# A change to a kernel

A Trainium2 kernel in Tile for eight cores. Each change is traced through the code before it is run; then its result is given, and at the end why.

## The inputs

From the reference program:

~~~python
kernel_name = 'mk_metaformer_d1_conv_nchw1024_r2_adc235'
~~~

The reference program's inputs, by name, type and shape, before any split over the cores:

~~~text
x: bfloat16 [4, 512, 24, 24]
L0_conv_global_token: bfloat16 [1, 1, 128]
L0_conv_in_proj_w: bfloat16 [512, 128]
L0_conv_conv_w: bfloat16 [256, 4]
L0_conv_conv_b: bfloat16 [256]
L0_conv_x_proj_w: bfloat16 [40, 256]
L0_conv_dt_proj_w: bfloat16 [256, 8]
L0_conv_dt_proj_b: bfloat16 [256]
L0_conv_A_log: bfloat16 [256, 16]
L0_conv_D: bfloat16 [256]
L0_conv_out_proj_w: bfloat16 [128, 256]
L0_ffn_memory_tokens: bfloat16 [256, 128, 512]
L0_ffn_memory_router: bfloat16 [512, 256]
~~~

## The kernel

This version passes the check below.

~~~python
import numpy as np
import concourse.bass as bass
from concourse import mybir
DT = mybir.dt
ACT = mybir.ActivationFunctionType
OP = mybir.AluOpType
F32, BF, F16, U32, I32 = DT.float32, DT.bfloat16, DT.float16, DT.uint32, DT.int32
UNITS = [384, 480, 480, 480, 480]
CHUNKS = [(0, 0, 384), (1, 0, 480), (2, 0, 480), (3, 0, 480), (4, 0, 288), (4, 288, 192)]
NST = 16
HW = 576
LOOK = 10
DVE_HC = set(range(92, 96))
LAG = 3
def input_shard_spec():
    batch = ("core_a", "core_b")
    return {
        "x": (batch, None, None, None),
        "L0_conv_dt_proj_w": ("hbm", None),
        "L0_conv_dt_proj_b": ("hbm",),
        "L0_conv_A_log": ("hbm", None),
        "L0_conv_D": ("hbm",),
        "L0_conv_out_proj_w": (None, "hbm"),
    }
def kernel(tc, ins, outs):
    nc = tc.nc
    x = ins["x"]
    out = outs[0]
    NU, NCH = len(UNITS), len(CHUNKS)
    ut0 = [sum(UNITS[:i]) for i in range(NU)]
    uhw0 = [t // 4 for t in ut0]
    unhw = [t // 4 for t in UNITS]
    cL = [c[2] for c in CHUNKS]
    nhw = [c // 4 for c in cL]
    hw0 = [sum(nhw[:i]) for i in range(NCH)]
    n8 = [n // 8 for n in nhw]
    groups = [list(range(8))]
    from contextlib import ExitStack
    es = ExitStack()
    with es:
        def sb(name, bufs=1):
            return es.enter_context(tc.tile_pool(name=name, bufs=bufs))
        cst = sb("cst")
        wk2 = sb("wk2", 2)
        wk3 = sb("wk3", 3)
        wk4 = sb("wk4", 4)
        whc = sb("whc", LAG + 3)
        ps = es.enter_context(tc.tile_pool(name="ps", bufs=1, space=bass.MemoryType.PSUM))
        psd = es.enter_context(tc.tile_pool(name="psd", bufs=3, space=bass.MemoryType.PSUM))
        def misc(shape, name):
            return ps.tile(shape, F32, name=name, tag="misc", bufs=4)
        def py_tile(shape):
            return ps.tile(shape, F32, name="py", tag="py", bufs=1)
        rcv0 = cst.tile([128, 8, 4], F32, name="rcv0")
        snd1 = [cst.tile([128, 8, 4 * n8[i]], BF, name=f"snd1_{i}") for i in range(NCH)]
        rcv1 = [cst.tile([128, 8, 4 * n8[i]], BF, name=f"rcv1_{i}") for i in range(NCH)]
        res = [cst.tile([128, 16, nhw[i]], BF, name=f"res_{i}") for i in range(NCH)]
        snd2 = [cst.tile([128, 16, n8[i]], BF, name=f"snd2_{i}") for i in range(NCH)]
        rcv3 = cst.tile([128, 8, 256], BF, name="rcv3")
        cdram = [nc.dram_tensor(f"c_scr{i}", [NST, UNITS[i]], BF) for i in range(NU)]
        shared = [rcv0[:], rcv3[:]] + [t[:] for t in rcv1] + [t[:] for t in res]
        cc = es.enter_context(tc.collective(replica_groups=groups, shared_outs=shared, sems=2 + 2 * NCH))
        s_e0, s_e3 = cc.sems[0], cc.sems[1]
        s_e1 = cc.sems[2:2 + NCH]
        s_e2 = cc.sems[2 + NCH:2 + 2 * NCH]
        es.enter_context(tc.manual_schedule())
        xv = x[0].rearrange("(c r) h w -> c r (h w)", r=4)
        xt = cst.tile([128, 4, HW], BF, name="xt")
        alog = cst.tile([128, NST], BF, name="alog")
        nc.scalar.dma_start(out=alog[:], in_=ins["L0_conv_A_log"][:, :])
        nc.sync.dma_start(out=xt[:, :, 0:unhw[0]], in_=xv[:, :, 0:unhw[0]])
        w_all = cst.tile([128, 4, 128], BF, name="w_all")
        nc.sync.dma_start(out=w_all[:], in_=ins["L0_conv_in_proj_w"][:, :].rearrange("(b e) d -> e b d", b=4))
        cw_all = cst.tile([128, 2, 4], BF, name="cw_all")
        nc.sync.dma_start(out=cw_all[:], in_=ins["L0_conv_conv_w"][:, :].rearrange("(b e) k -> e b k", b=2))
        cb_all = cst.tile([128, 2, 1], BF, name="cb_all")
        nc.sync.dma_start(out=cb_all[:], in_=ins["L0_conv_conv_b"][:].rearrange("(b e o) -> e b o", b=2, o=1))
        tok = cst.tile([128, 1], BF, name="tok")
        nc.sync.dma_start(out=tok[:], in_=ins["L0_conv_global_token"][0].rearrange("o d -> d o"))
        xw_all = cst.tile([40, 2, 128], BF, name="xw_all")
        nc.sync.dma_start(out=xw_all[:], in_=ins["L0_conv_x_proj_w"][:, :].rearrange("j (b e) -> j b e", b=2))
        dtw = cst.tile([128, 8], BF, name="dtw")
        nc.sync.dma_start(out=dtw[:], in_=ins["L0_conv_dt_proj_w"][:, :])
        dtb = cst.tile([128, 1], BF, name="dtb")
        nc.sync.dma_start(out=dtb[:], in_=ins["L0_conv_dt_proj_b"][:].unsqueeze(1))
        nc.sync.dma_start(out=xt[:, :, unhw[0]:HW], in_=xv[:, :, unhw[0]:HW])
        dD = cst.tile([128, 1], BF, name="dD")
        nc.sync.dma_start(out=dD[:], in_=ins["L0_conv_D"][:].unsqueeze(1))
        wo = cst.tile([128, 128], BF, name="wo")
        nc.sync.dma_start(out=wo[:], in_=ins["L0_conv_out_proj_w"][:, :])
        mk = np.ones((8, 128, 2), np.float32)
        for s in range(8):
            for ci in range(2):
                for j in range(n8[ci]):
                    if 1 <= hw0[ci] + s * n8[ci] + j <= 128:
                        mk[s, [b * n8[ci] + j for b in range(4)], ci] = 0.0
        rtr = cst.tile([128, 4, 256], BF, name="rtr")
        nc.sync.dma_start(out=rtr[:], in_=ins["L0_ffn_memory_router"][:, :].rearrange("(c r) m -> c r m", r=4))
        pid = nc.sync.partition_id()
        r64 = nc.sync.snap((pid % 2) * 64)
        lnmask = cst.tile([128, 2], F32, name="lnmask")
        nc.sync.dma_start(out=lnmask[:], in_=nc.inline_tensor(mk, "k_mk")[bass.ds(pid, 1)].rearrange("o k c -> (o k) c"))
        ident = cst.tile([128, 128], BF, name="ident")
        nc.gpsimd.memset(ident[:], 1.0)
        nc.gpsimd.affine_select(
            out=ident[:], in_=ident[:], pattern=[[-1, 128]], compare_op=OP.is_equal, fill=0.0, base=0, channel_multiplier=1
        )
        cM1 = cst.tile([128, 128], F16, name="cM1")
        nc.vector.memset(cM1[:], -1.0 / 512)
        cM1w = cst.tile([128, 512], F16, name="cM1w")
        nc.vector.memset(cM1w[:], 0.0)
        ones512 = cst.tile([128, 1], BF, name="ones512")
        nc.vector.memset(ones512[:], 1.0 / 512)
        vpid = nc.vector.partition_id()
        vhalf = nc.vector.snap(vpid % 2)
        vother = nc.vector.snap((vpid + 1) % 2)
        vbatch = nc.vector.snap(vpid // 2)
        xn = cst.tile([128, 4 + 2304], F16, name="xn")
        nc.vector.memset(xn[:, 0:3], 0.0)
        hst = cst.tile([128, NST, 484], BF, name="hst")
        dAr = cst.tile([128, LOOK + 2, 481], F32, name="dAr")
        nc.vector.memset(dAr[:, :, 0:1], 0.0)
        uT = [cst.tile([128, 2, 514], F16, name=f"u{k}") for k in range(3)]
        dtuT = [cst.tile([128, 514], BF, name=f"dtu{k}") for k in range(2)]
        pads = [cst.tile([128, 4, 4, 128], BF, name=f"pad{k}") for k in range(2)]
        nc.gpsimd.memset(pads[0][:], 0.0)
        for t_ in uT:
            nc.gpsimd.memset(t_[:, :, 480:514], 0.0)
        for t_ in dtuT:
            nc.gpsimd.memset(t_[:, 480:514], 0.0)
        cM0 = cst.tile([128, 128], F16, name="cM0")
        nc.vector.tensor_scalar(out=cM0[:], in0=ident[:], scalar1=-1.0 / 512, scalar2=None, op0=OP.add)
        id16 = cst.tile([128, 128], F32, name="id16")
        nc.vector.tensor_scalar(out=id16[:], in0=ident[:], scalar1=1.0 / 16, scalar2=None, op0=OP.mult)
        halfid = cst.tile([128, 128], BF, name="halfid")
        nc.vector.tensor_scalar(out=halfid[:], in0=ident[:], scalar1=0.5, scalar2=None, op0=OP.mult)
        mask64 = cst.tile([128, 64], BF, name="mask64")
        nc.vector.tensor_tensor(mask64[:], ident[:, 0:64], ident[:, 64:128], op=OP.add)
        m32 = cst.tile([128, 32], BF, name="m32")
        nc.vector.tensor_tensor(m32[:], mask64[:, 0:32], mask64[:, 32:64], op=OP.add)
        mask32 = cst.tile([128, 32, 16], BF, name="mask32")
        nc.vector.tensor_copy(mask32[:], m32[:].unsqueeze(2).to_broadcast([128, 32, 16]))
        nc.gpsimd.memset(pads[1][:], 0.0)
        onesf = cst.tile([128, 128], F32, name="onesf")
        nc.gpsimd.memset(onesf[:], 1.0 / 512)
        one1 = cst.tile([1, 64], F32, name="one1")
        nc.gpsimd.memset(one1[:], 1.0)
        warm = cst.tile([128, 1], F32, name="warm")
        nc.scalar.activation(warm[:], ones512[:], ACT.Exp)
        ex0 = cst.tile([128, NST], F32, name="ex0")
        nc.scalar.activation(ex0[:], alog[:], ACT.Exp)
        nc.scalar.activation(warm[:], ones512[:], ACT.Silu)
        def spin(k):
            pw = misc([128, 512], "spin")
            for _ in range(k):
                nc.tensor.matmul(pw[:], cM1[:], cM1w[:], start=True, stop=True)
        st = {}
        epsT = cst.tile([128, 2], F32, name="epsT")
        nc.gpsimd.memset(epsT[:, 0:1], 1e-6)
        nc.gpsimd.memset(epsT[:, 1:2], 1e-5)
        def rsqrt16_pool(v, c, n, nm):
            a = wk3.tile([n, 1], F32, name=f"a_{nm}")
            y = wk3.tile([n, 3], F32, name=f"y_{nm}")
            b = wk3.tile([n, 2], F32, name=f"b_{nm}")
            nc.scalar.activation(a[:], v, ACT.Identity, bias=epsT[0:n, c:c + 1])
            yield 2
            nc.gpsimd.tensor_scalar(
                out=y[:, 0:1].bitcast(I32), in0=a[:].bitcast(I32), scalar1=-0.5, scalar2=float(0x5F3759DF), op0=OP.mult, op1=OP.add
            )
            yield 1
            for k, c_ in ((0, 3.0), (1, 12.0)):
                nc.gpsimd.tensor_scalar(out=b[:, k:k + 1], in0=y[:, k:k + 1], scalar1=y[:, k:k + 1], scalar2=a[:], op0=OP.mult, op1=OP.mult)
                yield 1
                nc.gpsimd.tensor_scalar(
                    out=y[:, k + 1:k + 2], in0=b[:, k:k + 1], scalar1=c_, scalar2=y[:, k:k + 1], op0=OP.subtract, op1=OP.mult
                )
                yield 1 + k
            return y[:, 2:3]
        def rsqrt16(v, eps, n, nm):
            a = wk3.tile([n, 1], F32, name=f"a_{nm}")
            y = wk3.tile([n, 3], F32, name=f"y_{nm}")
            b = wk3.tile([n, 2], F32, name=f"b_{nm}")
            nc.vector.tensor_scalar(out=a[:], in0=v, scalar1=eps, scalar2=None, op0=OP.add)
            yield 1
            nc.vector.tensor_scalar(
                out=y[:, 0:1].bitcast(I32), in0=a[:].bitcast(I32), scalar1=-0.5, scalar2=float(0x5F3759DF), op0=OP.mult, op1=OP.add
            )
            for k, c in ((0, 3.0), (1, 12.0)):
                yield 1
                nc.vector.scalar_tensor_tensor(out=b[:, k:k + 1], in0=y[:, k:k + 1], scalar=a[:], in1=y[:, k:k + 1], op0=OP.mult, op1=OP.mult)
                yield 1
                nc.vector.scalar_tensor_tensor(out=y[:, k + 1:k + 2], in0=b[:, k:k + 1], scalar=c, in1=y[:, k:k + 1], op0=OP.subtract, op1=OP.mult)
            return y[:, 2:3]
        def ln_in(j):
            n, h0_ = unhw[j], uhw0[j]
            pc = misc([128, 4, n], "pc")
            for r in range(4):
                for q in range(4):
                    nc.tensor.matmul(pc[:, r, :], (cM0 if q == r else cM1)[:], xt[:, q, h0_:h0_ + n], start=(q == 0), stop=(q == 3))
            yield 1
            sq = wk2.tile([128, 4, n], BF, name="sq")
            nc.scalar.activation(sq[:], pc[:], ACT.Square)
            if j > 1:
                pcs = wk2.tile([128, 4, n], F16, name="pcs")
                nc.scalar.activation(pcs[:], pc[:], ACT.Copy)
                pc = pcs
            yield 1
            pv = misc([128, 1 + n], "pv")
            for r in range(4):
                nc.tensor.matmul(pv[0:n, 0:1], sq[:, r, :], ones512[:], start=(r == 0), stop=(r == 3))
            yield 1 if j > 1 else 2
            if j < 2:
                y = yield from rsqrt16(pv[0:n, 0:1], 1e-6, n, "in")
                yield 1
            else:
                y = yield from rsqrt16_pool(pv[0:n, 0:1], 0, n, "in")
            nc.tensor.matmul(pv[:, 1:1 + n], y.to_broadcast([n, 128]), id16[0:n, 0:n], start=True, stop=True)
            yield 1
            rsb = wk2.tile([128, n], F32, name="rsb")
            nc.scalar.activation(rsb[:], pv[:, 1:1 + n], ACT.Copy)
            yield 2
            xo = xn[:, 4 + ut0[j]:4 + ut0[j] + UNITS[j]].rearrange("p (h q w s) -> p q s h w", q=2, w=24, s=2)
            pcv = pc[:].rearrange("p (q s) (h w) -> p q s h w", q=2, w=24)
            rsv = rsb[:].rearrange("p (h w) -> p h w", w=24)
            for q in range(2):
                for s in range(2):
                    nc.vector.tensor_tensor(xo[:, q, s], pcv[:, q, s], rsv, op=OP.mult)
        def in_proj(j):
            L = UNITS[j]
            o = 1 if j == 0 else 0
            lo = 0 if j == 0 else ut0[j] + 1
            Lc = L + o
            u = uT[j % 3]
            st[j] = dict(u=u, o=o, Lc=Lc)
            pus = []
            for b in range(2):
                pu = misc([128, Lc], "pu")
                for k in range(4):
                    nc.tensor.matmul(pu[:], wk[:, b, k, :], xn[:, lo + k:lo + k + Lc], start=(k == 0), stop=(k == 3))
                    if k == 1 and j > 1:
                        yield 1
                pus.append(pu)
                yield 1
                if j > 1:
                    continue
                nc.scalar.activation(u[:, b, 0:Lc], pu[:], ACT.Silu, bias=cbf[:, b:b + 1])
            if j > 1:
                st["hold"] = True
                for b, pu in enumerate(pus):
                    nc.scalar.activation(u[:, b, 0:Lc], pu[:], ACT.Silu, bias=cbf[:, b:b + 1])
        def z_of(j):
            L = UNITS[j]
            pz = misc([128, L], "pz")
            nc.tensor.matmul(pz[:], wzT[:], xn[:, 4 + ut0[j]:4 + ut0[j] + L], start=True, stop=True)
            yield 1
            g = wk3.tile([128, L], BF, name="g")
            nc.scalar.activation(g[:], pz[:], ACT.Silu)
            st[j]["g"] = g
        def dt_of(j):
            u, Lc = st[j]["u"], st[j]["Lc"]
            pd = misc([128, Lc], "pd")
            for b in range(2):
                nc.tensor.matmul(pd[:], wdt[:, b, :], u[:, b, 0:Lc], start=(b == 0), stop=(b == 1))
            yield 1
            dtt = wk4.tile([128, Lc], F32, name="dtt")
            nc.scalar.activation(dtt[:], pd[:], ACT.Softplus, bias=dtbf[:])
            st[j]["dt"] = dtt
        def c_of(j, eng):
            L, u, o = UNITS[j], st[j]["u"], st[j]["o"]
            pC = misc([16, L], "pC")
            for b in range(2):
                nc.tensor.matmul(pC[:], xwT[:, b, 24:40], u[:, b, o:o + L], start=(b == 0), stop=(b == 1))
            yield 1
            cs_ = wk2.tile([16, L], BF, name="c_sb")
            if eng is nc.vector:
                eng.tensor_copy(cs_[:], pC[:])
            else:
                eng.activation(cs_[:], pC[:], ACT.Copy)
            nc.sync.dma_start(out=cdram[j][:, :], in_=cs_[:])
            crep = wk2.tile([128, NST, L], BF, name="crep")
            for k in range(4):
                nc.sync.dma_start(
                    out=crep[:, 4 * k:4 * k + 4, :].rearrange("p n t -> p (n t)"),
                    in_=cdram[j][4 * k:4 * k + 4, :].rearrange("n t -> (n t)").unsqueeze(0).to_broadcast([128, 4 * L]),
                )
            st[j]["crep"] = crep
        def b_of(j, eng):
            L, u, o = UNITS[j], st[j]["u"], st[j]["o"]
            nb = (L + 127) // 128
            pB = misc([128, nb, 16], "pB")
            for k in range(nb):
                cs = slice(o + 128 * k, o + 128 * k + 128)
                for b in range(2):
                    nc.tensor.matmul(pB[:, k, :], u[:, b, cs], xwT[:, b, 8:24], start=(b == 0), stop=(b == 1))
            yield 1
            bT = wk2.tile([128, nb, 16], BF, name="bT")
            if eng is nc.vector:
                eng.tensor_copy(bT[:], pB[:])
            else:
                eng.activation(bT[:], pB[:], ACT.Copy)
            yield 2
            Bd = wk2.tile([128, nb, 32, 16], BF, name="Bd")
            st[j]["Bd"] = Bd
            for k in range(0, nb, 2):
                kk = min(2, nb - k)
                nc.vector.tensor_tensor(
                    Bd[:, k:k + kk],
                    mask32[:].unsqueeze(1).to_broadcast([128, kk, 32, 16]),
                    bT[:, k:k + kk, :].unsqueeze(2).to_broadcast([128, kk, 32, 16]),
                    op=OP.mult,
                )
                yield 1
        def dtu_of(j, eng):
            L, u, o, Lc, dtt = UNITS[j], st[j]["u"], st[j]["o"], st[j]["Lc"], st[j]["dt"]
            nb = (L + 127) // 128
            dtu = dtuT[j % 2]
            eng.tensor_tensor(dtu[:, 0:Lc], dtt[:], u[:, 0, 0:Lc], op=OP.mult)
            yield 2
            pad = pads[j % 2]
            halves = (nc.vector, nc.scalar) if j == 0 else (nc.scalar,)
            pTs = []
            for e_ in halves:
                pT = misc([128, nb, 128], "pT")
                for k in range(nb):
                    nc.tensor.matmul(pT[:, k, :], dtu[:, o + 128 * k:o + 128 * k + 128], ident[:], start=True, stop=True)
                pTs.append(pT)
            yield 1
            for a in range(4):
                rows = slice(32 * a, 32 * a + 32)
                e_, pT = halves[a % len(halves)], pTs[a % len(halves)]
                if e_ is nc.scalar:
                    nc.scalar.activation(pad[rows, 0:nb, a, :], pT[rows], ACT.Copy)
                else:
                    e_.tensor_copy(pad[rows, 0:nb, a, :], pT[rows])
            st[j]["pad"] = pad
        dAs, pbs, hcs = {}, {}, {}
        def decay(g):
            i, n = divmod(g, NST)
            j, off, L = CHUNKS[i]
            o = st[j]["o"] + off
            dA = dAr[:, g % (LOOK + 2), 0:L + 1]
            nc.scalar.activation(dA[:, 1:L + 1], st[j]["dt"][:, o:o + L], ACT.Exp, scale=Aneg[:, n:n + 1])
            dAs[g] = dA
        def inject(g):
            i, n = divmod(g, NST)
            j, off, L = CHUNKS[i]
            pb = psd.tile([128, 1 + L], F32, name="pb")
            pad, Bd = st[j]["pad"], st[j]["Bd"]
            for q in range(L // 32):
                k, a = divmod(q + off // 32, 4)
                nc.tensor.matmul(pb[:, 1 + 32 * q:33 + 32 * q], pad[:, k, a, :], Bd[:, k, :, n], start=True, stop=True)
            nc.tensor.matmul(pb[:, 0:1], ident[:], st["h"][n], start=True, stop=True)
            pbs[g] = pb
        def scan(g):
            i, n = divmod(g, NST)
            j, off, L = CHUNKS[i]
            nc.vector.tensor_tensor_scan(hst[:, n, 1:L + 2], dAs.pop(g), pbs.pop(g)[:], 0.0, op0=OP.mult, op1=OP.add)
            h = hst[:, n, 2:L + 2]
            st["h"][n] = hst[:, n, L + 1:L + 2]
            hc = whc.tile([128, L], BF, name="hc")
            eng = nc.vector if g in DVE_HC else nc.gpsimd
            eng.tensor_tensor(hc[:], h, st[j]["crep"][:, n, off:off + L], op=OP.mult)
            hcs[g] = hc
        def readout(g):
            i, n = divmod(g, NST)
            j, off, L = CHUNKS[i]
            if n == 0:
                st["py", i] = py_tile([128, L])
                o = st[j]["o"] + off
                nc.tensor.matmul(st["py", i][:], diagD[:], st[j]["u"][:, 0, o:o + L], start=True, stop=False)
            nc.tensor.matmul(st["py", i][:], ident[:], hcs.pop(g)[:], start=False, stop=(n == NST - 1))
        def finish_chunk(i):
            j, off, L = CHUNKS[i]
            n = nhw[i]
            yg = wk2.tile([128, L], BF, name="yg")
            nc.vector.tensor_tensor(yg[:], st["py", i][:], st[j]["g"][:, off:off + L], op=OP.mult)
            yield 1
            po = misc([128, 4, n], "po")
            ygv = yg[:].rearrange("p (h q w s) -> p q s h w", q=2, w=24, s=2)
            for r in range(4):
                nc.tensor.matmul(po[:, r, :], woT[:], ygv[:, r // 2, r % 2], start=True, stop=False)
                nc.tensor.matmul(po[:, r, :], halfid[:], xt[:, r, hw0[i]:hw0[i] + n], start=False, stop=True)
            yield 1
            pov = po[:].rearrange("p r (s j) -> p s r j", s=8)
            nc.scalar.activation(snd1[i][:].rearrange("p s (r j) -> p s r j", r=4), pov, ACT.Copy)
            yield 1
            inc = cc.remote_dma_broadcast_einops(rcv1[i][:], snd1[i][:], remote_sem=s_e1[i], rearrange="R p S f -> S p R f")
            if i == 0:
                e0 = cst.tile([128, 4], F32, name="e0")
                nc.scalar.activation(e0[:], po[:, :, 0], ACT.Copy)
                yield 1
                inc0 = cc.remote_dma_broadcast_einops(rcv0[:], e0[:], remote_sem=s_e0, repeat="R p f -> S p R f")
            if i == NCH - 2:
                yield 3
            yield 3
            cc.wait_inc(s_e1[i], inc, acquire=[rcv1[i][:]])
            if i == 0:
                cc.wait_inc(s_e0, inc0, acquire=[rcv0[:]])
            m = n8[i]
            k = 4 * m
            last = i == NCH - 1
            rv = rcv1[i][:].rearrange("p (b e) f -> p b e f", e=2)
            if last:
                t = wk2.tile([128, 4, k], BF, name="t2")
                nc.vector.tensor_tensor(t[:], rv[:, :, 0], rv[:, :, 1], op=OP.add)
            def centered():
                pc = misc([128, 4, 4, m], "pc2")
                for r in range(4):
                    for q in range(4):
                        for e in range(2):
                            nc.tensor.matmul(
                                pc[:, r], (cM0 if q == r else cM1)[:], rv[:, :, e, q * m:(q + 1) * m],
                                start=(q == 0 and e == 0), stop=(q == 3 and e == 1),
                            )
                return pc[:].rearrange("p r b j -> p r (b j)")
            pc = centered()
            yield 1
            sq = wk2.tile([128, 4, k], BF, name="sq2")
            nc.scalar.activation(sq[:], pc, ACT.Square)
            yield 1 if i > 3 else 2
            pv = misc([128, 1 + k], "pv2")
            for r in range(4):
                nc.tensor.matmul(pv[0:k, 0:1], sq[:, r], ones512[:], start=(r == 0), stop=(r == 3))
            yield 1
            if last:
                y = yield from rsqrt16(pv[0:k, 0:1], 1e-5, k, "out")
            else:
                y = yield from rsqrt16_pool(pv[0:k, 0:1], 1, k, "out")
            if i < 2:
                ym = wk2.tile([k, 1], F32, name="ym")
                nc.gpsimd.tensor_tensor(ym[:], y, lnmask[0:k, i:i + 1], op=OP.mult)
                y = ym[:]
                yield 1
            if i < 2:
                pc = centered()
            nc.tensor.matmul(pv[:, 1:1 + k], y.to_broadcast([k, 128]), id16[0:k, 0:k], start=True, stop=True)
            yield 1
            rs = wk2.tile([128, k], F32, name="rsb2")
            nc.scalar.activation(rs[:], pv[:, 1:1 + k], ACT.Copy)
            yield 2
            ln = wk2.tile([128, 4, 4, m], BF, name="ln2")
            nc.vector.tensor_tensor(
                ln[:].rearrange("p r b j -> p r (b j)"),
                pc,
                rs[:].unsqueeze(1).to_broadcast([128, 4, k]),
                op=OP.mult,
            )
            yield 1
            lnv = ln[:].rearrange("p r b j -> p b r j")
            if last:
                tv = t[:].rearrange("p b (r j) -> p b r j", r=4)
                nc.vector.tensor_tensor(snd2[i][:].rearrange("p (b r) j -> p b r j", r=4), lnv, tv, op=OP.add)
            else:
                pS = misc([128, 4, 4 * m], "pS")
                nc.tensor.matmul(pS[:], ident[:], rv[:, :, 0], start=True, stop=False)
                nc.tensor.matmul(pS[:], ident[:], rv[:, :, 1], start=False, stop=False)
                nc.tensor.matmul(pS[:].rearrange("p b (r j) -> p b r j", r=4), ident[:], lnv, start=False, stop=True)
                yield 1
                nc.scalar.activation(snd2[i][:].rearrange("p (b r) j -> p b (r j)", r=4), pS[:], ACT.Copy)
                yield 1
            inc = 0
            for q in range(2):
                a = slice(8 * q, 8 * q + 8)
                inc += cc.remote_dma_broadcast_einops(
                    res[i][:, a, :].rearrange("p a (s j) -> p a s j", s=8), snd2[i][:, a, :], remote_sem=s_e2[i],
                    repeat="R p a j -> S p a R j",
                )
            yield 4
            cc.wait_inc(s_e2[i], inc, acquire=[res[i][:]])
            if i >= 2:
                yield from store(i)
        ov = out.rearrange("b (c r) h w -> c b r (h w)", r=4)
        def store_one(i, b):
            (nc.scalar if i == NCH - 1 and b % 2 else nc.sync).dma_start(
                out=ov[:, b, :, hw0[i]:hw0[i] + nhw[i]], in_=res[i][:, 4 * b:4 * b + 4, :]
            )
        def store(i):
            for b in range(4):
                store_one(i, b)
            yield 0
        def router():
            own = rcv0[:].rearrange("p (b e) r -> p b e r", e=2)[:, bass.ds(vbatch, 1)]
            t0 = cst.tile([128, 4], F32, name="t0")
            nc.vector.tensor_tensor(t0[:], own[:, 0, 0], own[:, 0, 1], op=OP.add)
            yield 1
            pm = misc([128, 4], "pm")
            nc.tensor.matmul(pm[:, 0:4], onesf[:], t0[:], start=True, stop=True)
            yield 4
            mean = cst.tile([128, 1], F32, name="mean")
            nc.vector.reduce_sum(mean[:], pm[:], axis=mybir.AxisListType.X)
            yield 1
            xc = cst.tile([128, 4], F32, name="xc0")
            nc.vector.tensor_scalar(out=xc[:], in0=t0[:], scalar1=mean[:], scalar2=None, op0=OP.subtract)
            yield 1
            sq = cst.tile([128, 4], F32, name="sq0")
            nc.vector.tensor_tensor(sq[:], xc[:], xc[:], op=OP.mult)
            yield 1
            pv = misc([128, 4], "pv0")
            nc.tensor.matmul(pv[:], onesf[:], sq[:], start=True, stop=True)
            yield 4
            var = cst.tile([128, 1], F32, name="var0")
            nc.vector.reduce_sum(var[:], pv[:], axis=mybir.AxisListType.X)
            yield 1
            rstd = yield from rsqrt16_pool(var[:], 1, 128, "r")
            yield 6
            x0 = cst.tile([128, 4], F32, name="x0")
            nc.vector.tensor_scalar(out=x0[:], in0=xc[:], scalar1=rstd, scalar2=1.0 / 16, op0=OP.mult, op1=OP.mult)
            yield 1
            xh = cst.tile([128, 4], BF, name="xh")
            nc.vector.tensor_copy(xh[:], x0[:])
            yield 1
            xl = cst.tile([128, 4], BF, name="xl")
            nc.vector.tensor_tensor(xl[:], x0[:], xh[:], op=OP.subtract)
            yield 1
            yield 3
            psc = misc([1, 256], "psc")
            k = 0
            for v in (xh, xl):
                for r in range(4):
                    nc.tensor.matmul(psc[:], v[:, r:r + 1], rtr[:, r, :], start=(k == 0), stop=(k == 7))
                    k += 1
            yield 7
            sc = cst.tile([1, 256], F32, name="sc")
            nc.vector.tensor_copy(sc[:], psc[:])
            yield 1
            top = cst.tile([1, 8], F32, name="top")
            idx = cst.tile([1, 8], U32, name="idx")
            nc.vector.max(top[:], sc[:])
            yield 1
            nc.vector.max_index(idx[:], top[:], sc[:])
            yield 1
            mem = cst.tile([128, 4, 512], BF, name="mem")
            mt = ins["L0_ffn_memory_tokens"]
            for k in range(8):
                v = nc.sync.value_load(idx[0:1, k:k + 1], min_val=0, max_val=255)
                nc.sync.dma_start(
                    out=mem[64 * (k % 2):64 * (k % 2) + 64, k // 2, :],
                    in_=mt[bass.ds(v, 1), bass.ds(r64, 64), :].rearrange("o t d -> (o t) d"),
                )
            st["mem"] = mem
            nm = cst.tile([1, 1], F32, name="nm")
            nc.vector.tensor_scalar(out=nm[:], in0=top[:, 0:1], scalar1=-1.0, scalar2=None, op0=OP.mult)
            yield 1
            ex = cst.tile([1, 8], F32, name="ex")
            nc.scalar.activation(ex[:], top[:], ACT.Exp, bias=nm[:])
            yield 2
            sm = cst.tile([1, 1], F32, name="sm")
            nc.vector.reduce_sum(sm[:], ex[:], axis=mybir.AxisListType.X)
            yield 1
            rc = cst.tile([1, 1], F32, name="rc")
            nc.vector.reciprocal(rc[:], sm[:])
            yield 1
            wts = cst.tile([1, 2, 4], F32, name="wts")
            nc.vector.tensor_scalar(
                out=wts[:].rearrange("p e k -> p k e"), in0=ex[:].rearrange("p (k e) -> p k e", e=2), scalar1=rc[:], scalar2=None, op0=OP.mult
            )
            yield 1
            pw = misc([128, 4], "pwt")
            nc.tensor.matmul(pw[0:64, :], one1[:], wts[:, 0, :], start=True, stop=True)
            nc.tensor.matmul(pw[64:128, :], one1[:], wts[:, 1, :], start=True, stop=True)
            yield 4
            wcol = cst.tile([128, 4], F32, name="wcol")
            nc.vector.tensor_copy(wcol[:], pw[:])
            yield 1
            st["wcol"] = wcol
        def combine():
            mem, wcol = st["mem"], st["wcol"]
            wd = cst.tile([128, 4, 64], BF, name="wd")
            for k in range(4):
                nc.vector.tensor_scalar(out=wd[:, k, :], in0=mask64, scalar1=wcol[:, k:k + 1], scalar2=None, op0=OP.mult)
            yield 1
            pm = misc([128, 4, 64], "pmem")
            for r in range(4):
                for k in range(4):
                    nc.tensor.matmul(
                        pm[:, r, :], mem[:, k, :].rearrange("p (c r) -> p r c", r=4)[:, r], wd[:, k, :], start=(k == 0), stop=(k == 3)
                    )
            cm = cst.tile([128, 256], BF, name="cm")
            nc.scalar.activation(cm[:], pm[:].rearrange("p r t -> p (r t)"), ACT.Copy)
            yield 1
            inc = cc.remote_dma_broadcast_einops(rcv3[:], cm[:], remote_sem=s_e3, repeat="R p f -> S p R f")
            yield 6
            cc.wait_inc(s_e3, inc, acquire=[rcv3[:]])
            yield 1
            for i in range(2):
                yield from add_memory(i)
        def add_memory(i):
            lo, hi = max(1, hw0[i]), min(129, hw0[i] + nhw[i])
            for b in range(4):
                dst = res[i][:, 4 * b:4 * b + 4, lo - hw0[i]:hi - hw0[i]]
                pM = misc([128, 4, hi - lo], "pM")
                for e in range(2):
                    a, z = max(lo, 1 + 64 * e), min(hi, 65 + 64 * e)
                    if a >= z:
                        continue
                    src = rcv3[:, 2 * b + e, :].rearrange("p (r t) -> p r t", r=4)[:, :, a - 1 - 64 * e:z - 1 - 64 * e]
                    nc.tensor.matmul(pM[:, :, a - lo:z - lo], ident[:], dst[:, :, a - lo:z - lo], start=True, stop=False)
                    nc.tensor.matmul(pM[:, :, a - lo:z - lo], ident[:], src, start=False, stop=True)
                yield 1
                nc.scalar.activation(dst, pM[:], ACT.Copy)
                store_one(i, b)
                yield 1
        def run(gen):
            for _ in gen:
                pass
        def step(gen, k=1):
            for _ in range(k):
                next(gen, None)
        spin(5)
        ln0 = ln_in(0)
        step(ln0, 2)
        spin(1)
        step(ln0)
        cwf = cst.tile([128, 2, 4], F32, name="cwf")
        wp = cst.tile([128, 2, 128], BF, name="wp")
        cbf = cst.tile([128, 2], F32, name="cbf")
        xwp = cst.tile([40, 2, 128], BF, name="xwp")
        wz = cst.tile([128, 128], BF, name="wz")
        order = ((0, vhalf), (1, vother))
        for s, v in order:
            nc.vector.tensor_copy(cwf[:, s:s + 1, :], cw_all[:, bass.ds(v, 1), :])
        diag = cst.tile([128, 2, 4, 128], BF, name="diag")
        def cdiag(s, k):
            nc.vector.tensor_scalar(out=diag[:, s, k, :], in0=ident[:], scalar1=cwf[:, s, k:k + 1], scalar2=None, op0=OP.mult)
        nc.vector.tensor_copy(wp[:, 0:1, :], w_all[:, bass.ds(vhalf, 1), :])
        for k in range(4):
            cdiag(0, k)
        wk = cst.tile([128, 2, 4, 128], F16, name="wk")
        def fold(s):
            pw = misc([128, 512], "pw")
            nc.tensor.matmul(pw[:], wp[:, s, :], diag[:, s].rearrange("p k e -> p (k e)"), start=True, stop=True)
            nc.scalar.activation(wk[:, s].rearrange("p k e -> p (k e)"), pw[:], ACT.Copy)
        fold(0)
        spin(2)
        nc.vector.tensor_copy(wp[:, 1:2, :], w_all[:, bass.ds(vother, 1), :])
        step(ln0)
        cdiag(1, 0)
        step(ln0)
        cdiag(1, 1)
        step(ln0)
        cdiag(1, 2)
        step(ln0)
        cdiag(1, 3)
        step(ln0)
        fold(1)
        for s, v in order:
            nc.vector.tensor_copy(cbf[:, s:s + 1].unsqueeze(2), cb_all[:, bass.ds(v, 1), :])
        step(ln0, 2)
        nc.vector.tensor_copy(xn[:, 3:4], tok[:])
        for s, v in order:
            nc.vector.tensor_copy(xwp[:, s:s + 1, :], xw_all[:, bass.ds(v, 1), :])
        px = misc([128, 512], "px")
        for s in range(2):
            nc.tensor.matmul(px[:, 40 * s:40 * s + 40], xwp[:, s, :], ident[0:40, 0:40], start=True, stop=True)
        nc.tensor.matmul(px[0:8, 128:256], dtw[:], ident[:], start=True, stop=True)
        spin(2)
        run(ln0)
        proj = in_proj(0)
        step(proj)
        xwT = cst.tile([128, 2, 40], BF, name="xwT")
        nc.vector.tensor_copy(xwT[:], px[:, 0:80].rearrange("p (a b) -> p a b", a=2))
        dtwT = cst.tile([8, 128], BF, name="dtwT")
        nc.vector.tensor_copy(dtwT[:], px[0:8, 128:256])
        pdw = misc([128, 512], "pdw")
        for s in range(2):
            nc.tensor.matmul(pdw[:, 128 * s:128 * s + 128], xwp[0:8, s, :], dtwT[:], start=True, stop=True)
        step(proj)
        wdt = cst.tile([128, 2, 128], F16, name="wdt")
        nc.vector.tensor_copy(wdt[:], pdw[:, 0:256].rearrange("p (a b) -> p a b", a=2))
        dtbf = cst.tile([128, 1], F32, name="dtbf")
        nc.vector.tensor_copy(dtbf[:], dtb[:])
        Aneg = cst.tile([128, NST], F32, name="Aneg")
        nc.vector.tensor_scalar(out=Aneg[:], in0=ex0[:], scalar1=-1.0, scalar2=None, op0=OP.mult)
        run(proj)
        nc.scalar.activation(warm[:], ones512[:], ACT.Softplus)
        run(dt_of(0))
        run(c_of(0, nc.vector))
        bgen = b_of(0, nc.vector)
        step(bgen, 2)
        pg = misc([128, 16], "pg")
        for b in range(2):
            nc.tensor.matmul(
                pg[:], st[0]["u"][:, b, 0:1].to_broadcast([128, 128]), xwT[:, b, 8:24], start=(b == 0), stop=(b == 1)
            )
        nc.scalar.activation(warm[:], ones512[:], ACT.Exp)
        ln1 = ln_in(1)
        step(ln1)
        dgen = dtu_of(0, nc.vector)
        step(dgen, 2)
        dg = cst.tile([128, 1], F32, name="dg")
        nc.vector.tensor_copy(dg[:], dtuT[0][:, 0:1])
        h0 = cst.tile([128, 16], BF, name="h0")
        nc.vector.tensor_scalar(out=h0[:], in0=pg[:], scalar1=dg[:], scalar2=None, op0=OP.mult)
        st["h"] = [h0[:, n:n + 1] for n in range(NST)]
        run(bgen)
        run(dgen)
        step(ln1)
        decay(0)
        step(ln1)
        Df = cst.tile([128, 1], F32, name="Df")
        diagD = cst.tile([128, 128], BF, name="diagD")
        wzT = cst.tile([128, 128], BF, name="wzT")
        woT = cst.tile([128, 128], BF, name="woT")
        def late_weights():
            nc.vector.tensor_copy(Df[:], dD[:])
            nc.vector.tensor_copy(wz[:].unsqueeze(1), w_all[:, bass.ds(vhalf + 2, 1), :])
            yield 1
            nc.vector.tensor_scalar(out=diagD[:], in0=ident[:], scalar1=Df[:], scalar2=None, op0=OP.mult)
            pt = misc([128, 512], "pt")
            nc.tensor.matmul(pt[:, 0:128], wz[:], ident[:], start=True, stop=True)
            nc.tensor.matmul(pt[:, 128:256], wo[:], ident[:], start=True, stop=True)
            yield 1
            nc.scalar.activation(wzT[:], pt[:, 0:128], ACT.Copy)
            nc.scalar.activation(woT[:], pt[:, 128:256], ACT.Copy)
        total = NST * NCH
        due = []
        def fast(gen, k):
            i = 0
            for d in gen:
                i += d
                if i >= k:
                    yield i // k
                    i %= k
        def at(g, gen):
            due.append([g, gen])
        def unit(j):
            st["hold"] = j == 1
            yield from in_proj(j)
            if j == 1:
                yield from z_of(0)
            yield from z_of(j)
            yield from dt_of(j)
            st["hold"] = False
            at(g, b_of(j, nc.scalar))
            at(g + (j > 1), c_of(j, nc.scalar))
            at(g + 1 + (j > 1), dtu_of(j, nc.gpsimd if j > 1 else nc.vector))
        at(0, late_weights())
        at(1, fast(ln1, 3))
        at(5, unit(1))
        for j in range(2, NU):
            b = NST * (j - 2)
            at(b - 6 if j > 2 else 1, ln_in(j))
            at(b + 12 if j > 2 else 16, unit(j))
        at(30, fast(router(), 3))
        at(54, combine())
        for i in range(NCH):
            at(NST * (i + 1) + LAG + 1, finish_chunk(i))
        nxt = 1
        def emit_decays(k):
            nonlocal nxt
            while k and nxt < total and nxt <= g + LOOK and not st.get("hold") and "dt" in st.get(CHUNKS[nxt // NST][0], {}):
                decay(nxt)
                nxt += 1
                k -= 1
        g = 0
        emit_decays(2)
        inject(0)
        inject(1)
        while g < total + LAG or due:
            for d in list(due):
                while d[0] <= g:
                    k = next(d[1], None)
                    if k is None:
                        due.remove(d)
                        break
                    d[0] += k
            emit_decays(2 if nxt - g < (6 if g > 8 else 10) else 1)
            if g + 2 < total:
                inject(g + 2)
            if g < total:
                scan(g)
            if 0 <= g - LAG < total:
                readout(g - LAG)
            g += 1
~~~

## The check

Each version is built for the chip and then run in the instruction-level simulator with its race detector on. The run must end, and the outputs must be finite and agree with the reference within bounds. A version can fail by a data race, a semaphore race, a deadlock, NaN or inf, wrong values, a read of memory that it has not written, or a refusal by the build. The simulator fills memory that was never written with NaN and refuses most reads of bytes that still belong to an earlier tile. Tile gives a tile its slot at its first write; tiles of one tag take their slots in the order in which the code first writes them, while other ready work may be reordered; a deadlock over slots is found when the kernel is built. The race detector takes semaphore waits and drains, with what follows from them, as order. Queue order serves between TensorE's matmuls and transposes, except in the row-tile case below; on another engine it does not order a compute instruction's write after an earlier compute instruction's read, whatever the distance. It also counts as data races, when nothing orders them, two engines on one PSUM bank and 32-partition quadrant, reads included; two matmuls from different row tiles of one tiling mode into one bank and quadrant; and two Pool instructions in which different Q7 cores both read or both write the same 16 partitions, the cores being counted from each operand's start partition. A wait on an engine's compute instruction covers its earlier compute instructions. Most reads of SBUF or PSUM bytes last written under another tensor's name are refused, padding included.

## Change 1, to the kernel above

~~~diff
--- before.py
+++ after.py
@@ -73,6 +73,7 @@
         nc.sync.dma_start(out=w_all[:], in_=ins["L0_conv_in_proj_w"][:, :].rearrange("(b e) d -> e b d", b=4))
         cw_all = cst.tile([128, 2, 4], BF, name="cw_all")
         nc.sync.dma_start(out=cw_all[:], in_=ins["L0_conv_conv_w"][:, :].rearrange("(b e) k -> e b k", b=2))
+        nc.sync.dma_start(out=xt[:, :, unhw[0]:uhw0[2]], in_=xv[:, :, unhw[0]:uhw0[2]])
         cb_all = cst.tile([128, 2, 1], BF, name="cb_all")
         nc.sync.dma_start(out=cb_all[:], in_=ins["L0_conv_conv_b"][:].rearrange("(b e o) -> e b o", b=2, o=1))
         tok = cst.tile([128, 1], BF, name="tok")
@@ -83,7 +84,7 @@
         nc.sync.dma_start(out=dtw[:], in_=ins["L0_conv_dt_proj_w"][:, :])
         dtb = cst.tile([128, 1], BF, name="dtb")
         nc.sync.dma_start(out=dtb[:], in_=ins["L0_conv_dt_proj_b"][:].unsqueeze(1))
-        nc.sync.dma_start(out=xt[:, :, unhw[0]:HW], in_=xv[:, :, unhw[0]:HW])
+        nc.sync.dma_start(out=xt[:, :, uhw0[2]:HW], in_=xv[:, :, uhw0[2]:HW])
         dD = cst.tile([128, 1], BF, name="dD")
         nc.sync.dma_start(out=dD[:], in_=ins["L0_conv_D"][:].unsqueeze(1))
         wo = cst.tile([128, 128], BF, name="wo")
@@ -193,7 +194,7 @@
             return y[:, 2:3]
         def ln_in(j):
             n, h0_ = unhw[j], uhw0[j]
-            pc = misc([128, 4, n], "pc")
+            pc = py_tile([128, 4, n]) if j == 1 else misc([128, 4, n], "pc")
             for r in range(4):
                 for q in range(4):
                     nc.tensor.matmul(pc[:, r, :], (cM0 if q == r else cM1)[:], xt[:, q, h0_:h0_ + n], start=(q == 0), stop=(q == 3))
@@ -205,7 +206,7 @@
                 nc.scalar.activation(pcs[:], pc[:], ACT.Copy)
                 pc = pcs
             yield 1
-            pv = misc([128, 1 + n], "pv")
+            pv = psd.tile([128, 1 + n], F32, name="pb") if j == 1 else misc([128, 1 + n], "pv")
             for r in range(4):
                 nc.tensor.matmul(pv[0:n, 0:1], sq[:, r, :], ones512[:], start=(r == 0), stop=(r == 3))
             yield 1 if j > 1 else 2
@@ -217,7 +218,10 @@
             nc.tensor.matmul(pv[:, 1:1 + n], y.to_broadcast([n, 128]), id16[0:n, 0:n], start=True, stop=True)
             yield 1
             rsb = wk2.tile([128, n], F32, name="rsb")
-            nc.scalar.activation(rsb[:], pv[:, 1:1 + n], ACT.Copy)
+            if j == 1:
+                nc.vector.tensor_copy(rsb[:], pv[:, 1:1 + n])
+            else:
+                nc.scalar.activation(rsb[:], pv[:, 1:1 + n], ACT.Copy)
             yield 2
             xo = xn[:, 4 + ut0[j]:4 + ut0[j] + UNITS[j]].rearrange("p (h q w s) -> p q s h w", q=2, w=24, s=2)
             pcv = pc[:].rearrange("p (q s) (h w) -> p q s h w", q=2, w=24)
@@ -237,14 +241,14 @@
                 pu = misc([128, Lc], "pu")
                 for k in range(4):
                     nc.tensor.matmul(pu[:], wk[:, b, k, :], xn[:, lo + k:lo + k + Lc], start=(k == 0), stop=(k == 3))
-                    if k == 1 and j > 1:
+                    if k == 1 and j > 0:
                         yield 1
                 pus.append(pu)
                 yield 1
-                if j > 1:
+                if j > 0:
                     continue
                 nc.scalar.activation(u[:, b, 0:Lc], pu[:], ACT.Silu, bias=cbf[:, b:b + 1])
-            if j > 1:
+            if j > 0:
                 st["hold"] = True
                 for b, pu in enumerate(pus):
                     nc.scalar.activation(u[:, b, 0:Lc], pu[:], ACT.Silu, bias=cbf[:, b:b + 1])
@@ -629,26 +633,28 @@
         def fold(s):
             pw = misc([128, 512], "pw")
             nc.tensor.matmul(pw[:], wp[:, s, :], diag[:, s].rearrange("p k e -> p (k e)"), start=True, stop=True)
+            yield 1
             nc.scalar.activation(wk[:, s].rearrange("p k e -> p (k e)"), pw[:], ACT.Copy)
-        fold(0)
-        spin(2)
+        run(fold(0))
+        ln1 = ln_in(1)
+        step(ln1)
         nc.vector.tensor_copy(wp[:, 1:2, :], w_all[:, bass.ds(vother, 1), :])
+        for k in range(4):
+            step(ln0)
+            cdiag(1, k)
+        step(ln1)
+        fold1 = fold(1)
+        step(fold1)
         step(ln0)
-        cdiag(1, 0)
-        step(ln0)
-        cdiag(1, 1)
-        step(ln0)
-        cdiag(1, 2)
-        step(ln0)
-        cdiag(1, 3)
-        step(ln0)
-        fold(1)
         for s, v in order:
             nc.vector.tensor_copy(cbf[:, s:s + 1].unsqueeze(2), cb_all[:, bass.ds(v, 1), :])
         step(ln0, 2)
+        step(ln1)
         nc.vector.tensor_copy(xn[:, 3:4], tok[:])
         for s, v in order:
             nc.vector.tensor_copy(xwp[:, s:s + 1, :], xw_all[:, bass.ds(v, 1), :])
+        step(ln0)
+        run(fold1)
         px = misc([128, 512], "px")
         for s in range(2):
             nc.tensor.matmul(px[:, 40 * s:40 * s + 40], xwp[:, s, :], ident[0:40, 0:40], start=True, stop=True)
@@ -657,59 +663,64 @@
         run(ln0)
         proj = in_proj(0)
         step(proj)
+        step(ln1)
         xwT = cst.tile([128, 2, 40], BF, name="xwT")
         nc.vector.tensor_copy(xwT[:], px[:, 0:80].rearrange("p (a b) -> p a b", a=2))
+        step(ln1)
         dtwT = cst.tile([8, 128], BF, name="dtwT")
         nc.vector.tensor_copy(dtwT[:], px[0:8, 128:256])
+        step(ln1)
+        dtbf = cst.tile([128, 1], F32, name="dtbf")
+        nc.vector.tensor_copy(dtbf[:], dtb[:])
+        step(ln1)
+        Aneg = cst.tile([128, NST], F32, name="Aneg")
+        nc.vector.tensor_scalar(out=Aneg[:], in0=ex0[:], scalar1=-1.0, scalar2=None, op0=OP.mult)
+        step(ln1)
+        Df = cst.tile([128, 1], F32, name="Df")
+        diagD = cst.tile([128, 128], BF, name="diagD")
+        wzT = cst.tile([128, 128], BF, name="wzT")
+        woT = cst.tile([128, 128], BF, name="woT")
+        nc.vector.tensor_copy(Df[:], dD[:])
+        step(ln1)
+        nc.vector.tensor_copy(wz[:].unsqueeze(1), w_all[:, bass.ds(vhalf + 2, 1), :])
+        nc.vector.tensor_scalar(out=diagD[:], in0=ident[:], scalar1=Df[:], scalar2=None, op0=OP.mult)
+        step(proj)
         pdw = misc([128, 512], "pdw")
         for s in range(2):
             nc.tensor.matmul(pdw[:, 128 * s:128 * s + 128], xwp[0:8, s, :], dtwT[:], start=True, stop=True)
-        step(proj)
         wdt = cst.tile([128, 2, 128], F16, name="wdt")
         nc.vector.tensor_copy(wdt[:], pdw[:, 0:256].rearrange("p (a b) -> p a b", a=2))
-        dtbf = cst.tile([128, 1], F32, name="dtbf")
-        nc.vector.tensor_copy(dtbf[:], dtb[:])
-        Aneg = cst.tile([128, NST], F32, name="Aneg")
-        nc.vector.tensor_scalar(out=Aneg[:], in0=ex0[:], scalar1=-1.0, scalar2=None, op0=OP.mult)
+        step(ln1)
+        step(ln1)
         run(proj)
         nc.scalar.activation(warm[:], ones512[:], ACT.Softplus)
         run(dt_of(0))
+        bgen = b_of(0, nc.vector)
+        step(bgen)
         run(c_of(0, nc.vector))
-        bgen = b_of(0, nc.vector)
-        step(bgen, 2)
+        step(bgen)
         pg = misc([128, 16], "pg")
         for b in range(2):
             nc.tensor.matmul(
                 pg[:], st[0]["u"][:, b, 0:1].to_broadcast([128, 128]), xwT[:, b, 8:24], start=(b == 0), stop=(b == 1)
             )
         nc.scalar.activation(warm[:], ones512[:], ACT.Exp)
-        ln1 = ln_in(1)
-        step(ln1)
+        step(bgen)
         dgen = dtu_of(0, nc.vector)
         step(dgen, 2)
+        run(bgen)
         dg = cst.tile([128, 1], F32, name="dg")
         nc.vector.tensor_copy(dg[:], dtuT[0][:, 0:1])
         h0 = cst.tile([128, 16], BF, name="h0")
         nc.vector.tensor_scalar(out=h0[:], in0=pg[:], scalar1=dg[:], scalar2=None, op0=OP.mult)
         st["h"] = [h0[:, n:n + 1] for n in range(NST)]
-        run(bgen)
+        decay(0)
         run(dgen)
-        step(ln1)
-        decay(0)
-        step(ln1)
-        Df = cst.tile([128, 1], F32, name="Df")
-        diagD = cst.tile([128, 128], BF, name="diagD")
-        wzT = cst.tile([128, 128], BF, name="wzT")
-        woT = cst.tile([128, 128], BF, name="woT")
         def late_weights():
-            nc.vector.tensor_copy(Df[:], dD[:])
-            nc.vector.tensor_copy(wz[:].unsqueeze(1), w_all[:, bass.ds(vhalf + 2, 1), :])
-            yield 1
-            nc.vector.tensor_scalar(out=diagD[:], in0=ident[:], scalar1=Df[:], scalar2=None, op0=OP.mult)
             pt = misc([128, 512], "pt")
             nc.tensor.matmul(pt[:, 0:128], wz[:], ident[:], start=True, stop=True)
             nc.tensor.matmul(pt[:, 128:256], wo[:], ident[:], start=True, stop=True)
-            yield 1
+            yield 2
             nc.scalar.activation(wzT[:], pt[:, 0:128], ACT.Copy)
             nc.scalar.activation(woT[:], pt[:, 128:256], ACT.Copy)
         total = NST * NCH
@@ -724,7 +735,6 @@
         def at(g, gen):
             due.append([g, gen])
         def unit(j):
-            st["hold"] = j == 1
             yield from in_proj(j)
             if j == 1:
                 yield from z_of(0)
@@ -735,12 +745,12 @@
             at(g + (j > 1), c_of(j, nc.scalar))
             at(g + 1 + (j > 1), dtu_of(j, nc.gpsimd if j > 1 else nc.vector))
         at(0, late_weights())
-        at(1, fast(ln1, 3))
-        at(5, unit(1))
+        at(1, ln1)
+        at(1, unit(1))
         for j in range(2, NU):
             b = NST * (j - 2)
-            at(b - 6 if j > 2 else 1, ln_in(j))
-            at(b + 12 if j > 2 else 16, unit(j))
+            at(b - 6 if j > 2 else 9, ln_in(j))
+            at(b + 12 if j > 2 else 17, unit(j))
         at(30, fast(router(), 3))
         at(54, combine())
         for i in range(NCH):
@@ -764,7 +774,7 @@
                         due.remove(d)
                         break
                     d[0] += k
-            emit_decays(2 if nxt - g < (6 if g > 8 else 10) else 1)
+            emit_decays(3 if g < 6 else 2 if nxt - g < 6 else 1)
             if g + 2 < total:
                 inject(g + 2)
             if g < total:
~~~

### Trace

1. Hunks in order.
- DMA loads: `xt` columns 96:216 move earlier, and the tail load becomes 216:576 (`uhw0[2]` = (384+480)/4 = 216).
- `ln_in(1)`: `pc` comes from tag `py` (1 buf), `pv` from psd `pb` (3 bufs), and `rsb` is copied by Vector.
- `in_proj`: unit 1 now takes the `j > 1` path, with extra yields, both `pu` held, and `hold` set there.
- Prologue: `fold` yields between matmul and copy; `ln1` is interleaved with `ln0`; `Df`, `wz`, `diagD`, `dtbf` and `Aneg` move; `b_of`, `c_of` and `decay(0)` are reordered.
- `late_weights` loses its first stage.
- Schedule: `ln1` at 1, `unit(1)` at 1, `ln_in(2)` 1→9, `unit(2)` 16→17.
- `emit_decays` counts change.

2. Loads. Does `ln_in(1)` read loaded columns? It reads `xt[:, q, 96:216]`, exactly the first new DMA. `ln_in(2)` starts at 216, which the second covers. The two ranges meet at 216 and neither overlaps the other.

3. PSUM size and tags. `pc` is 4·120·4 = 1920 bytes and `pv` is 121·4 = 484, each within a 2 KiB bank. Would `name="pb"` with variable `pv` open a new tag? The list `snd1 = [cst.tile(..., name=f"snd1_{i}") ...]` keeps six tiles alive in a one-buffer pool, so the name sets the tag. Banks stay at 4+1+3 = 8.

4. Slots of `misc` in the prologue. Spin, pc0, spin and pv0 come first; then fold 0's `pw` takes a free one and ends. Fold 1's `pw` is written with pc0 and pv0 live: three. `step(ln0)` reads pv0 into rsb and `run(fold1)` reads `pw`. Then px and spin are written with pc0 live, and `run(ln0)` ends pc0. pu0 and px; then `xwT` and `dtwT` end px; then pu1 and pdw. Later pg plus two pT make three. No tile needs a fifth slot.

5. `py` and `pb`. ln0 after pv needs eight resumes to reach the yield after rsb; the code gives 4+1+2+1 = 8, and `run(ln0)` does the multiply. ln1 after pv: six steps reach y2, then the two beside `wdt` give the broadcast matmul and the Vector copy. So ln1's `pv` is finished before `inject(0)`, and three `pb` are free for injects 0, 1, 2. ln1's multiply runs at g=1 and releases `py`; `readout(0)` first writes its own `py` at g=3. No cycle there.

6. Moved names. `Aneg` is written before `decay(0)`; `dtbf` before `dt_of(0)`; `diagD` before `readout(0)`; `wz` before `late_weights` at g=0. `wzT` and `woT` are written at g=2 (yield 2) and `z_of(0)` reads `wzT` at g=5. `wdt` precedes `dt_of(0)`. `h0` reads `dtuT[0]` after `step(dgen, 2)`. Each read follows its writer.

7. unit(1). At g=1 ln1's entry precedes unit(1) in `due`, so `xn` 388:868 is written first; in_proj(1) reads 385..867. Stages: g=1,2 pu0; g=3,4 pu1; g=5 both Silu and pz; g=6, g=7 gates and pd; g=8 Softplus and `hold` False. b, c and dtu of unit 1 start at g=9, and `pad` is complete at g=12, `Bd` at g=12. `inject(16)` comes at g=14. The inputs are ready.

8. Decays. Before the loop nxt=3; after g=0,1,2 it is 6, 9, 12; g=3 is limited by `nxt <= g + LOOK` to 14; g=4 gives 15. Hold from g=5 through g=7; at g=8 decay 15, then 16 at g=9. Scan 8 has its decay. Ring reuse: decay nxt ≤ g+10 overwrites the slot of nxt−12 ≤ g−2, already scanned.

9. unit(2) against ln_in(2). Is `xn` for unit 2 written before unit(2) reads it? `at(b - 6 if j > 2 else 9, ln_in(j))` starts ln2 at g=9. Its yields: pc at 9 (1), sq and pcs at 10 (1), pv at 11 (1), then `rsqrt16_pool`: a at 12 (2), y0 at 14 (1), b0 at 15 (1), y1 at 16 (1), b1 at 17 (1), y2 at 18 (`yield 1 + k` = 2), matmul at 20 (1), rsb at 21 (2). The writes `nc.vector.tensor_tensor(xo[:, q, s], ...)` come at g=23. The total is 14.

10. `at(b + 12 if j > 2 else 17, unit(j))` starts unit(2) at g=17, only 8 later. in_proj(2) has `lo = ut0[2] + 1` = 865 and `Lc` = 480, and its first matmul reads `xn[:, 865:1345]`. Written by then: `memset(xn[:, 0:3])`, `tok` at 3, ln0 4:388, ln1 388:868. ln2's columns 868:1348 are untouched. At g=17 to 20 all eight matmuls are emitted on these, at g=21 the Silu.

11. Could another line delay unit(2)? `due` advances by the yielded counts alone; no test looks at ln_in's state, and ln2's entry at g=17 issues only b1. The matmuls precede the writes in the code, so Tile's tracking makes the later write wait for the read, not the reverse. The earlier numbers, 1 and 16, left 15 for the same 14; units 3 and 4 have 18. Only unit 2 falls short.

12. Result of the read. `xn` is a one-buffer `cst` tile already holding its slot from the memset, so no earlier tile owns these bytes; they are the never-written fill, NaN. It would reach `pu`, `u`, dt, B, C and chunk 2 onward through scan state `st["h"]`.

13. Remaining places. ln3 at g=10 holds `misc` beside ln2: pv2 and pv3 stay live to g=21 and g=22. unit(2) holds pu0 and pu1 from 17 and 19 to 21, so all four slots are taken at g=19. finish_chunk(0) starts at g=20 with its Vector multiply, and writes `po` at g=21. At g=21 ln2's rsb and unit(2)'s Silu come first in `due`, so slots free before it; at g=20 nothing new from `misc` is needed. No slot deadlock appears before the faulty read.

14. Weighing. The read of unwritten `xn[:, 868:1348]` by in_proj(2) is certain on every schedule, since the emission order fixes it. The forecast is a failure by a read of never-written memory; the same fault could be reported through the NaN it brings.

Verdict before the run: it reads memory that it has not written, or goes out of bounds (chance of passing: 4 in 100).

### Result

The version read memory that it had not written, or went out of bounds.

~~~text
concourse.bass_interp.WorkerFailure: Worker process crashed during simulation: 1 (exit code 1), 2 (exit code 1), 3 (exit code 1), 4 (exit code 1), 5 (exit code 1), 6 (exit code 1), 7 (exit code 1), 8 (exit code 1)
Worker 1 raised RuntimeError: Attempt to read data for sbuf tensor xn_187 (id: 49) accessed memory that's partially uninitialized
(The other workers' errors are in this exception's `raised`, and on stderr.)
~~~

## Trying a fix

Steps 9 and 10 found this fault. The message's sbuf tensor `xn_187` is their `xn`: `in_proj(2)` starts at 17, while `ln_in(2)`, moved to 9, writes columns 868:1348 only at 23. Its 14 iterations must end by 17, so it has to start by 3.

~~~diff
--- before.py
+++ after.py
@@ -750,5 +750,5 @@
         for j in range(2, NU):
             b = NST * (j - 2)
-            at(b - 6 if j > 2 else 9, ln_in(j))
+            at(b - 6 if j > 2 else 3, ln_in(j))
             at(b + 12 if j > 2 else 17, unit(j))
         at(30, fast(router(), 3))
~~~

`ln_in(2)` now writes `xn` at g=17, and its entry in `due` precedes `unit(2)`. Moving `unit(2)` to 23 instead would leave `pad` missing at `inject(32)`, g=30. The new risk is `misc`: three tiles at g=3, four at g=10 (pv2, pB, pC, pc3), four again at g=28, so these points fit four slots. A fault hidden beyond the first read stays possible. Chance of passing: 88 in 100.

The patched version passed the check.

The passing run confirms that `ln_in(2)` started at 3 feeds `unit(2)` in time; the patched version was not run on a chip. The patch cures the fault and gives up the later start at 9, so `ln_in(2)` now runs beside `unit(1)`. Its forecast's "four at g=10 (pv2, pB, pC, pc3)" is false: `b_of(1)` and `c_of(1)`, due at 8, issue matmul and copy both at g=9, leaving pv2 and pc3.

## Why change 1 failed

The rule is Tile's: dependencies follow the written order, so a write issued after a read waits for it and cannot feed it. In the passing kernel `ln_in(2)` started at 1 and wrote at 15, one tick before `unit(2)` at 16. By the code a chip would be harmed too: it would convolve whatever bytes SBUF held there, spoiling unit 2 and, through the scan state, later chunks. That is not run.

The trace in hindsight. The forecast was right. Steps 9 and 10 decided it, and step 11 closed the way out: its comparison holds on recount, 15 ticks for 14 before the change, 18 for units 3 and 4, 8 here. The result settles the report's form: the uninitialised read is refused before any NaN result. Step 3 rested on an inference, drawn from a list of tiles, that the name sets the tag; the verdict did not depend on it. In the patched version the check found no second fault; that version starts `ln_in(2)` at 3, so its pass does not test step 13's slot count for the start at 9.

To carry over. When start numbers in a hand-written issue schedule move, sum the producer generator's yields from its new start and check that its write is emitted before the consumer's first read, since dependency tracking follows emission order.
